# A change to a kernel

A Trainium2 kernel in Tile for eight cores. Each change is traced through the code before it is run; then its result is given, and at the end why.

## The inputs

From the reference program:

~~~python
kernel_name = 'mk_decoder_preln_d1_seqx_r4_683c66'
~~~

The reference program's inputs, by name, type and shape, before any split over the cores:

~~~text
x: bfloat16 [32, 128, 256]
ctx_1024: bfloat16 [32, 128, 256]
L0_attn_Wq: bfloat16 [256, 256]
L0_attn_bq: bfloat16 [256]
L0_attn_Wk: bfloat16 [256, 256]
L0_attn_bk: bfloat16 [256]
L0_attn_Wv: bfloat16 [256, 256]
L0_attn_bv: bfloat16 [256]
L0_attn_Wo: bfloat16 [256, 256]
L0_attn_bo: bfloat16 [256]
L0_xattn_Wq: bfloat16 [256, 256]
L0_xattn_Wk: bfloat16 [256, 256]
L0_xattn_Wv: bfloat16 [256, 256]
L0_ffn_w1_w: bfloat16 [1024, 256]
L0_ffn_w1_s: bfloat16 [1024]
L0_ffn_w2_w: bfloat16 [1024, 256]
L0_ffn_w2_s: bfloat16 [1024]
L0_ffn_h1_w: bfloat16 [1024, 1024]
L0_ffn_h1_s: bfloat16 [1024]
L0_ffn_h2_w: bfloat16 [1024, 1024]
L0_ffn_h2_s: bfloat16 [1024]
L0_ffn_w3_w: bfloat16 [256, 1024]
L0_ffn_w3_s: bfloat16 [256]
~~~

## The kernel

This version passes the check below. Parts that the changes do not touch are left out, as marked.

~~~python
from contextlib import ExitStack
from concourse import mybir
F32 = mybir.dt.float32
BF16 = mybir.dt.bfloat16
ACT = mybir.ActivationFunctionType
ALU = mybir.AluOpType
AX = mybir.AxisListType
ENG = mybir.EngineType
GROUPS = [list(range(8))]
EIGHT = ("core_a", "core_b", "hbm")
NB = 4
CARRY = 2
LOW, HIGH = 1e-20, 1e20
def input_shard_spec():
    rows = (EIGHT, None)
    vec = (EIGHT,)
    return {
        "x": (EIGHT, None, None),
        "ctx_1024": (EIGHT, None, None),
        "L0_ffn_w1_w": rows,
        "L0_ffn_w2_w": rows,
        "L0_ffn_h1_w": rows,
        "L0_ffn_h2_w": rows,
        "L0_ffn_w3_w": rows,
        "L0_ffn_w1_s": vec,
        "L0_ffn_w2_s": vec,
        "L0_ffn_h1_s": vec,
        "L0_ffn_h2_s": vec,
        "L0_ffn_w3_s": vec,
    }
ON_DVE = {
    ("aT", 2), ("aT", 3), ("cT", 1), ("cT", 2), ("fw", 0), ("fw", 2), ("kT", 1), ("kT", 2), ("q2", 1), ("q2", 2),
    ("v2", 1), ("xT1", 1), ("xT1", 2), "xWv",
}
MASKS = ["ddps", "dppp", "dppp", "dppp"]
X2_POOL = {0, 1}
GATE_POOL = {(0, 0), (0, 2), (1, 0), (1, 2)}
V_BIAS = ["e", "e", "e", "p"]
ODD_ACT = {0, 3}
SPLIT = {0}
SEQUENCE = [
    2, 4, 3, 0, 47, 48, 49, 5, 50, 1, 7, 6, 9, 51, 8, 119, 52, 53, 120, 121, 10, 188, 54, 122, 189, 58, 190, 55, 62,
    123, 191, 59, 56, 124, 63, 60, 112, 57, 40, 61, 13, 41, 192, 64, 125, 14, 65, 193, 113, 69, 130, 219, 66, 126,
    68, 70, 67, 42, 131, 71, 150, 44, 72, 19, 73, 74, 43, 75, 194, 81, 20, 127, 17, 76, 77, 195, 25, 18, 128, 11,
    196, 129, 15, 78, 12, 132, 16, 133, 21, 197, 136, 117, 45, 138, 22, 137, 26, 140, 46, 134, 79, 139, 199, 118,
    80, 198, 23, 135, 141, 30, 200, 82, 27, 24, 201, 83, 202, 142, 143, 84, 144, 250, 207, 114, 28, 145, 85, 181,
    146, 205, 86, 147, 87, 116, 115, 148, 251, 208, 182, 149, 88, 186, 203, 209, 206, 29, 151, 89, 187, 252, 152,
    204, 90, 183, 253, 153, 91, 254, 184, 255, 92, 154, 210, 211, 256, 155, 212, 257, 213, 93, 185, 156, 214, 258,
    31, 215, 95, 259, 157, 260, 94, 216, 158, 32, 159, 217, 98, 99, 96, 218, 160, 33, 261, 97, 220, 161, 289, 262,
    100, 221, 263, 101, 162, 102, 268, 103, 163, 34, 264, 222, 104, 269, 35, 164, 167, 223, 270, 36, 224, 265, 105,
    168, 225, 106, 166, 107, 266, 108, 165, 226, 267, 169, 109, 170, 227, 37, 171, 110, 228, 271, 172, 38, 111, 272,
    229, 173, 273, 279, 321, 275, 230, 274, 335, 174, 322, 324, 326, 276, 323, 336, 175, 277, 331, 39, 325, 337,
    327, 176, 280, 281, 338, 282, 332, 231, 278, 328, 329, 339, 333, 235, 330, 334, 283, 234, 344, 284, 177, 285,
    233, 340, 232, 178, 341, 286, 236, 237, 342, 287, 238, 343, 239, 345, 288, 240, 241, 346, 242, 347, 243, 290,
    348, 349, 244, 291, 245, 350, 292, 246, 351, 293, 294, 247, 295, 352, 248, 179, 296, 354, 249, 353, 297, 355,
    298, 180, 356, 299, 378, 300, 357, 379, 369, 380, 358, 374, 381, 370, 372, 411, 371, 375, 359, 373, 376, 412,
    364, 377, 413, 360, 365, 414, 367, 415, 361, 366, 407, 362, 416, 368, 301, 363, 417, 408, 419, 303, 418, 409,
    382, 410, 387, 423, 302, 424, 420, 304, 428, 421, 305, 429, 422, 425, 306, 307, 308, 388, 383, 384, 385, 309,
    389, 386, 310, 320, 390, 311, 426, 312, 430, 313, 391, 431, 314, 427, 315, 392, 316, 432, 438, 317, 393, 394,
    395, 318, 433, 396, 434, 319, 459, 463, 460, 451, 461, 464, 455, 462, 452, 435, 453, 456, 439, 457, 454, 440,
    465, 441, 466, 458, 472, 442, 473, 474, 397, 398, 399, 400, 467, 401, 468, 469, 470, 402, 471, 403, 436, 404,
    477, 405, 437, 478, 406, 443, 444, 475, 445, 482, 446, 476, 483, 447, 479, 480, 484, 481, 448, 485, 449, 492,
    486, 450, 487, 488, 493, 489, 494, 490, 495, 491, 496,
]
class Bank:
    def __init__(self, kind, dtype=F32):
        self.kind, self.dtype = kind, dtype
        self.rels, self.slot, self.t = 0, None, None
    def __getitem__(self, k):
        return self.t[k]
class Op:
    def __init__(self, eng, cost, fn, deps, acq, rel, table, rows):
        self.eng, self.cost, self.fn, self.deps = eng, cost, fn, deps
        self.acq, self.rel, self.table, self.rows = acq, rel, table, rows
        self.end, self.weight = None, 0.8 if rows else 1.0
class Clock:
    TICK, START = 8192 / 2.4, 8650
    def __init__(self):
        self.columns = [0.0] * 64
    def pace(self, t):
        k = min(int((t + self.START) / self.TICK), 63)
        if self.columns[k - 1] < 3060:
            return 1.625
        return 1.0 if self.columns[k - 2] >= 3060 else 0.8125
    def count(self, t0, t1, columns):
        for k in range(64):
            lo, hi = max(t0, k * self.TICK - self.START), min(t1, (k + 1) * self.TICK - self.START)
            if hi > lo:
                self.columns[k] += columns * (hi - lo) / (t1 - t0)
class Plan:
    KINDS = {"mm": (0, 1, 2, 3), "f": (2, 3, 0, 1), "s": (4, 5, 6, 7)}
    def __init__(self, idle):
        self.ops = []
        self.idle = idle
    def op(self, eng, cost, fn, deps=(), acq=(), rel=(), table=None, rows=False):
        o = Op(eng, cost, fn, [d for d in deps if d is not None], list(acq), list(rel), table, rows)
        for b in o.rel:
            b.rels += 1
        self.ops.append(o)
        return o
    def replay(self):
        free = list(range(8))
        for o in self.ops:
            for b in o.acq:
                b.slot = free.pop(0)
            o.fn()
            for b in o.rel:
                b.rels -= 1
                if b.rels == 0:
                    free.append(b.slot)
    def at(self, t):
        o = Op("X", 0, None, [], [], [], None, False)
        o.end = t
        return o
    def order(self, sequence):
        free = {e: 0.0 for e in ("PE", "ACT", "DVE", "POOL", "WIRE")}
        slot_free = [0.0] * 8
        table, rows = "exp", False
        s_left = sum(1 for o in self.ops if any(b.kind == "s" for b in o.acq))
        out, clock = [], Clock()
        for i in sequence:
            o = self.ops[i]
            t, pick = max(free[o.eng], self.after(o)), []
            for b in o.acq:
                allowed = self.KINDS[b.kind] + (self.KINDS["s"] if b.kind == "f" and s_left == 0 else ())
                pick.append(min((i for i in allowed if i not in pick), key=lambda i: slot_free[i]))
                t = max(t, slot_free[pick[-1]] + 190)
            assert t < float("inf"), "no bank"
            cost = o.cost
            if o.eng == "PE":
                begun = max(free["PE"], 700)
                pace = clock.pace(begun)
                n = int((t - begun - 50) / 107 if pace > 1.5 else (t - begun - 100) * 0.85 / 66)
                unused = [i for i in range(8) if slot_free[i] <= begun]
                if n > 0 and unused:
                    out.append(lambda n=n, i=unused[0]: self.idle(i, n))
                    clock.count(begun, begun + n * 66 * pace, n * 128)
                cost = o.cost * clock.pace(t)
                clock.count(t, t + cost, o.cost * 1.94 * o.weight)
                if o.rows != rows:
                    cost += 108
                rows = o.rows
            if o.table and o.table != table:
                cost += 1283
                table = o.table
            o.end = t + cost
            free[o.eng] = o.end
            for b, i in zip(o.acq, pick):
                b.slot, b.done = i, 0.0
                slot_free[i] = float("inf")
# ... lines 151 to 159 left out
    def after(o):
        t = 0.0
        for d in o.deps:
            if d.eng != o.eng:
                t = max(t, d.end + (0 if d.eng == "X" else 350 if d.eng == "WIRE" or o.eng == "WIRE" else 190))
            elif o.eng not in ("PE", "WIRE"):
                t = max(t, d.end + 125)
        return t
def kernel(tc, ins, outs):
# ... lines 169 to 172 left out
    def idle(slot, n):
        t = pp.tile([128, 512], F32, name="idle", tag=f"p{slot}", bufs=1)
        for _ in range(n):
            pe.matmul(t[:, 0:128], lhsT=zeros["w"][:], rhs=zeros["w"][:], start=True, stop=True)
    plan = Plan(idle)
    into = [plan]
    def op(*a, **k):
        return into[-1].op(*a, **k)
    with ExitStack() as stack:
# ... lines 182 to 184 left out
        def single(shape, dtype, name):
            return cp.tile(shape, dtype, name=name)
        def psum(b):
            n = 512 if b.dtype == F32 else 1024
            b.t = pp.tile([128, n], b.dtype, name=f"ps{b.slot}", tag=f"p{b.slot}", bufs=1)
        class Buf:
            def __init__(self, shape, dtype, name, bufs):
                self.args = (shape, dtype, name, bufs)
                self.t = None
            def __getitem__(self, k):
                if self.t is None:
                    shape, dtype, name, bufs = self.args
                    self.t = wp.tile(shape, dtype, name=name, bufs=bufs)
                return self.t[k]
# ... lines 199 to 217 left out
        def load_w(eng, n, t):
            wnat[n] = single([128, 2, 256], BF16, n)
            eng.dma_start(out=wnat[n][:], in_=ins["L0_" + n].rearrange("(m p) i -> p m i", p=128))
            came[n] = plan.at(t)
        def load_ffn(eng, n, p, when):
            t = single([p, ins["L0_ffn_" + n + "_w"].shape[1]], BF16, n + "n")
            s = single([p, 1], BF16, n + "s")
            eng.dma_start(out=t[:], in_=ins["L0_ffn_" + n + "_w"][:, :])
            eng.dma_start(out=s[:], in_=ins["L0_ffn_" + n + "_s"][:].unsqueeze(1))
            nat[n] = (t, s)
            came[n] = plan.at(when)
# ... lines 229 to 259 left out
        v1 = [single([128, 16, 17], BF16, f"v1_{b}") for b in range(NB)]
        v2 = [single([128, 16, 17], BF16, f"v2_{b}") for b in range(NB)]
        recs = single([128, NB, 16], F32, "recs")
        def mk_band():
            pool.memset(band[:], 0.0)
            pool.affine_select(out=band[:], in_=band[:], compare_op=ALU.not_equal, fill=1.0,
                               base=0, pattern=[[-32, 4], [-16, 2], [-1, 16]], channel_multiplier=1)
        def mk_par():
            dve.tensor_reduce(out=par[:], in_=band[:].rearrange("p j a d -> p a j d"), axis=AX.XY, op=ALU.add)
            dve.tensor_scalar(out=parq[:], in0=par[:], scalar1=0.25, scalar2=None, op0=ALU.mult)
        def mk_causal():
            pool.memset(causal[:], 1.0)
            pool.affine_select(out=causal[:], in_=causal[:], compare_op=ALU.is_ge, fill=0.0,
                               base=0, pattern=[[0, 4], [1, 128]], channel_multiplier=-1)
        def mk_ones():
            for t in v1 + v2:
                pool.memset(t[:, :, 16:17], 1.0)
            pool.memset(y[CARRY][:, 256:], 0.0)
# ... lines 278 to 282 left out
        def evac(key, n, dst, src, deps, rel, half=False):
            if key in ON_DVE:
                cost = (n / 1.92 if half else n / 0.96) + 66
                return op("DVE", cost, lambda: dve.tensor_copy(out=dst(), in_=src()), deps, rel=rel)
            return op("ACT", n / 1.2 + 51, lambda: act.copy(out=dst(), in_=src()), deps, rel=rel)
        def flat(t):
            return t.rearrange("p a b -> p (a b)")
        def prep(n, key):
            wT[n] = single([128, 2, 256], BF16, n + "T")
            b = Bank("mm", BF16)
            def mm():
                psum(b)
                for kb in range(2):
                    for mb in range(2):
                        c = kb * 256 + mb * 128
                        pe.transpose(b[:, c : c + 128], wnat[n][:, mb, kb * 128 : kb * 128 + 128], ident[:])
            t = op("PE", 264, mm, [came[n]], acq=[b])
            wready[n] = evac(key, 512, lambda: flat(wT[n][:]), lambda: b[:, 0:512], [t], [b], True)
# ... lines 301 to 321 left out
        def open_link():
            link["cc"] = stack.enter_context(
                tc.collective(replica_groups=GROUPS, shared_outs=[d for d, _ in shared], sems=len(shared) - 3))
        def send(i):
            cc = link["cc"]
            d, s = shared[i]
            inc = cc.remote_dma_broadcast_einops(d, s, remote_sem=cc.sems[i], repeat="R p f -> S p R f")
            cc.wait_inc(cc.sems[i], inc, acquire=[d])
        c_link = op("POOL", 200, open_link)
        def scaled(n, extra=None):
            t, s = nat[n]
            def f():
                if extra is None:
                    dve.tensor_scalar(out=t[:], in0=t[:], scalar1=s[:], scalar2=None, op0=ALU.mult)
                else:
                    dve.tensor_scalar(out=t[:], in0=t[:], scalar1=s[:], scalar2=extra, op0=ALU.mult, op1=ALU.mult)
            return t, op("DVE", 129 + t.shape[1] * 0.261, f, [came[n]])
        def ffn_weight(i):
            b = Bank("mm", BF16)
            if i == 0:
                srcs = [scaled("w1", 0.5), scaled("w2")]
                def mm():
                    psum(b)
                    for w, (o, _) in enumerate(srcs):
                        for kb in range(2):
                            c = (w * 2 + kb) * 128
                            pe.transpose(b[:, c : c + 128], o[:, kb * 128 : kb * 128 + 128], ident[:])
                cols, dst = 512, shared[0][1]
            else:
                srcs = [scaled(("h1", "h2", "w3")[i - 1])]
                p = 32 if i == 3 else 128
                cols, dst = 8 * p, shared[i][1]
                def mm():
                    psum(b)
                    for kb in range(8):
                        pe.transpose(b[:, kb * p : kb * p + p], srcs[0][0][:, kb * 128 : kb * 128 + 128], ident[0:p, 0:p])
            t = op("PE", (264, 528, 528, 200)[i], mm, [o for _, o in srcs], acq=[b])
            e = evac(("fw", i), cols, lambda: dst, lambda: b[:, 0:cols], [t], [b], True)
            g = op("POOL", 100, lambda: send(i), [e, c_link])
            landed.append(op("WIRE", cols * 5.69, lambda: None, [g]))
        x1 = single([128, NB, 256], F32, "x1")
        x2 = single([128, NB, 256], F32, "x2")
        kT = single([128, NB, 2, 2, 128], BF16, "kT")
        x3T = single([128, NB, 2, 128], BF16, "x3T")
        def heads(t):
            return t.rearrange("p (h d) -> p h d", h=16)
        def layernorm(src, deps, cost=323):
            st = Buf([128, 6], F32, "st", 4)
            mv = Buf([128, 2], F32, "mv", 4)
            ve = Buf([128, 1], F32, "ve", 4)
            rs = Buf([128, 1], F32, "rs", 4)
            xn = Buf([128, 256], BF16, "xn", 4)
            def stats():
                dve.bn_stats(out=st[:], in_=src)
            def aggr():
                dve.bn_aggr(out=mv[:], in_=st[:])
            def eps():
                dve.tensor_scalar(out=ve[:], in0=mv[:, 1:2], scalar1=1e-5, scalar2=None, op0=ALU.add)
            def rstd():
                pool.tensor_tensor(out=rs[:], in0=ve[:], in1=halfneg[:], op=ALU.pow)
            def norm():
                dve.tensor_scalar(out=xn[:], in0=src, scalar1=mv[:, 0:1], scalar2=rs[:],
                                  op0=ALU.subtract, op1=ALU.mult)
            a = op("DVE", 335, stats, deps)
            a = op("DVE", 75, aggr, [a])
            a = op("DVE", 70, eps, [a])
            r = op("POOL", 505, rstd, [a])
            return xn, op("DVE", cost, norm, [r])
        def flip(src, ready, dst, key):
            b = Bank("mm", BF16)
            def mm():
                psum(b)
                for kb in range(2):
                    pe.transpose(b[:, kb * 128 : kb * 128 + 128], src[:, kb * 128 : kb * 128 + 128], ident[:])
            t = op("PE", 130, mm, ready, acq=[b])
            return evac(key, 256, dst, lambda: b[:, 0:256], [t], [b], True)
        def tok_major(ps, xT, w, bi=None):
            for kb in range(2):
                pe.matmul(ps[:, 0:256], lhsT=xT[:, kb, :], rhs=wT[w][:, kb, :],
                          start=(kb == 0), stop=(kb == 1 and bi is None))
            if bi is not None:
                pe.matmul(ps[:, 0:256], lhsT=ones[:], rhs=bias[:, bi, :], start=False, stop=True)
        def chan_major(ps, col, xT, w, bi=None):
            for mb in range(2):
                dst = ps[:, col + mb * 128 : col + mb * 128 + 128]
                for kb in range(2):
                    pe.matmul(dst, lhsT=w(kb, mb), rhs=xT[:, kb, :],
                              start=(kb == 0), stop=(kb == 1 and bi is None))
                if bi is not None:
                    pe.matmul(dst, lhsT=bias[:, bi, mb * 128 : mb * 128 + 128], rhs=ones[:], start=False, stop=True)
        def plain(n):
            return lambda kb, mb: wT[n][:, kb, mb * 128 : mb * 128 + 128]
        def ctx_side(b):
            cT = Buf([128, 2, 128], BF16, "cT", 3)
            f = flip(ctx_bf[:, b, :], [came["ctx"]], lambda: flat(cT[:]), ("cT", b))
            bk, bv = Bank("mm"), Bank("mm")
            def mk():
                psum(bk)
                chan_major(bk, 0, cT, plain("xattn_Wk"))
            def even():
                (dve.tensor_scalar_mul if ("kT", b) in ON_DVE else act.mul)(flat(kT[:, b, 0]), bk[:, 0:256], 0.25)
            def odd():
                if ("kT1", b) in ON_DVE:
                    dve.tensor_scalar(out=flat(kT[:, b, 1]), in0=bk[:, 0:256], scalar1=parq[:, 1:2], scalar2=None, op0=ALU.mult)
                else:
                    act.mul(out=flat(kT[:, b, 1]), in_=bk[:, 0:256], mul=parq[:, 1:2])
            def mv():
                psum(bv)
                tok_major(bv, cT, "xattn_Wv")
            t = op("PE", 264, mk, [f, wready["xattn_Wk"]], acq=[bk])
            k = [op("DVE", 335, even, [t], rel=[bk]) if ("kT", b) in ON_DVE
                 else op("ACT", 264, even, [t], rel=[bk]),
                 op("DVE", 394, odd, [t, c_par], rel=[bk]) if ("kT1", b) in ON_DVE
                 else op("ACT", 357, odd, [t, c_par], rel=[bk])]
            t = op("PE", 264, mv, [f, wready["xattn_Wv"]], acq=[bv])
            v = evac(("v2", b), 256, lambda: v2[b][:, :, 0:16], lambda: heads(bv[:, 0:256]), [t, c_ones], [bv])
            return k, v
        def pv(pts, ready, extra, v):
            o = Bank("mm")
            def mm(j, first):
                def fn():
                    if first:
                        psum(o)
                    for blk in range(2):
                        for pr in range(2):
                            h, c = blk * 8 + j * 2 + pr, (blk * 2 + pr) * 128
                            pe.matmul(o[:, h * 17 : h * 17 + 17], lhsT=pts[j][:, c : c + 128],
                                      rhs=v[:, h, :], start=True, stop=True)
                return fn
            ts = []
            for i, j in enumerate(ready):
                ts.append(op("PE", 86, mm(j, i == 0), [ready[j], extra] + ts[-1:], acq=[o] if i == 0 else ()))
                ts[-1].weight = 0.42
            return o, ts[-1]
        def hv(o):
            return o[:, 0:272].rearrange("p (h e) -> p h e", e=17)
        def attn1(b):
            xn, r = layernorm(x_bf[:, b, :], [came["x"][b]], 256)
            xT = Buf([128, 2, 128], BF16, "xT", 4)
            f = flip(xn, [r], lambda: flat(xT[:]), ("xT1", b))
            sv = Bank("mm")
            e = Buf([128, 4, 128], BF16, "e", 2)
            qk = Buf([128, 4, 128], BF16, "qk", 3)
            qm = Buf([128, 2, 128], BF16, "qm", 3)
            def mv():
                psum(sv)
                tok_major(sv, xT, "attn_Wv", 2 if V_BIAS[b] == "e" else None)
            def vadd(eng, src):
                return lambda: eng.tensor_tensor(out=v1[b][:, :, 0:16], in0=heads(src()), in1=heads(bv[:]), op=ALU.add)
            ph = []
            for blks in [(0,), (1,)] if b in SPLIT else [(0, 1)]:
                n, q = len(blks), Bank("mm")
                part = slice(blks[0], 4, 1 if n == 2 else 2)
                qpart = slice(blks[0], blks[0] + n)
                def mqk(q=q, blks=blks):
                    psum(q)
                    for i, (w, bi) in enumerate((("attn_Wq", 0), ("attn_Wk", 1))):
                        for m, blk in enumerate(blks):
                            c = (i * len(blks) + m) * 128
                            for kb in range(2):
                                pe.matmul(q[:, c : c + 128], lhsT=plain(w)(kb, blk), rhs=xT[:, kb, :], start=(kb == 0), stop=False)
                            pe.matmul(q[:, c : c + 128], lhsT=bias[:, bi, blk * 128 : blk * 128 + 128], rhs=ones[:],
                                      start=False, stop=True)
                def ex(q=q, n=n, part=part):
                    act.activation(out=e[:, part, :], in_=q[:, 0 : n * 256].rearrange("p (a b) -> p a b", b=128),
                                   func=ACT.Exp, bias=minus[:])
                def phi(q=q, n=n, part=part):
                    dve.scalar_tensor_tensor(out=qk[:, part, :], in0=e[:, part, :], scalar=1.0,
                                             in1=q[:, 0 : n * 256].rearrange("p (a b) -> p a b", b=128),
                                             op0=ALU.min, op1=ALU.max)
                def odd(qpart=qpart):
                    if b in ODD_ACT:
                        act.mul(out=qm[:, qpart, :], in_=qk[:, qpart, :], mul=par[:, 1:2])
                    else:
                        dve.tensor_scalar(out=qm[:, qpart, :], in0=qk[:, qpart, :], scalar1=par[:, 1:2],
                                          scalar2=None, op0=ALU.mult)
                t = op("PE", 396 * n, mqk, [f, wready["attn_Wq"], wready["attn_Wk"], came["bias"]], acq=[q])
                x = op("ACT", n * 256 / 1.2 + 144, ex, [t], table="exp")
                u = op("DVE", n * 256 / 0.96 + 68, phi, [x], rel=[q])
                ph.append(op("ACT", n * 107 + 186, odd, [u, c_par]) if b in ODD_ACT
                          else op("DVE", n * 35 + 127, odd, [u, c_par]))
            t = op("PE", 393 if V_BIAS[b] == "e" else 264, mv, [f, wready["attn_Wv"]], acq=[sv])
            if V_BIAS[b] == "e":
                vr = evac(("v1", b), 256, lambda: v1[b][:, :, 0:16], lambda: heads(sv[:, 0:256]), [t, c_ones], [sv])
            elif V_BIAS[b] == "v":
                vr = op("DVE", 335, vadd(dve, lambda: sv[:, 0:256]), [t, c_ones, came["bo"]], rel=[sv])
            else:
                vb = Buf([128, 256], BF16, "vb", 2)
                vr = evac(("v1", b), 256, lambda: vb[:], lambda: sv[:, 0:256], [t], [sv])
                vr = op("POOL", 623, vadd(pool, lambda: vb[:]), [vr, c_ones, came["bo"]])
            sb = [Bank("s") for j in range(4)]
            def ms(blk):
                def fn():
                    for p in range(2):
                        for j in range(4):
                            if blk == 0 and p == 0:
                                psum(sb[j])
                            g = slice(32 * j, 32 * j + (32 if p else 16))
                            c = (blk * 2 + p) * 128
                            pe.matmul(sb[j][:, c : c + 128], lhsT=qk[g, 2 + blk, :],
                                      rhs=qm[g, blk, :] if p else qk[g, blk, :], start=True, stop=True)
                return fn
            t = op("PE", 132, ms(0), [ph[0]], acq=sb, rows=True)
            t = op("PE", 132, ms(1), [t, ph[-1]], rows=True)
            pts = [Buf([128, 4, 128], BF16, "pt", 12) for j in range(4)]
            def on_dve(j):
                return lambda: dve.tensor_tensor(out=flat(pts[j][:]), in0=sb[j][:], in1=flat(causal[:]), op=ALU.mult)
            def on_act(j):
                return lambda: act.copy(out=flat(pts[j][:]), in_=sb[j][:])
            def on_sbuf(j):
                return lambda: dve.tensor_tensor(out=flat(pts[j][:]), in0=flat(pts[j][:]), in1=flat(causal[:]), op=ALU.mult)
            def on_pool(j):
                return lambda: pool.affine_select(out=pts[j][:], in_=pts[j][:], compare_op=ALU.is_ge, fill=0.0,
                                                  base=0, pattern=[[0, 4], [1, 128]], channel_multiplier=-1)
            done = {}
            for how in "pds":
                for j in range(4):
                    if MASKS[b][j] != how:
                        continue
                    if how == "d":
                        done[j] = op("DVE", 602, on_dve(j), [t, c_causal], rel=[sb[j]])
                        continue
                    c = op("ACT", 478, on_act(j), [t], rel=[sb[j]])
                    if how == "p":
                        done[j] = op("POOL", 579, on_pool(j), [c])
                    else:
                        done[j] = op("DVE", 335, on_sbuf(j), [c, c_causal])
            ranks = sorted(range(4), key=lambda j: "dps".index(MASKS[b][j]))
            done = {j: done[j] for j in ranks}
            class Flat:
                def __init__(self, p):
                    self.p = p
                def __getitem__(self, k):
                    return flat(self.p[:])[k]
            o, t = pv([Flat(p) for p in pts], done, vr, v1[b])
            den = Buf([128, 16, 1], F32, "den", 2)
            rec = Buf([128, 16, 1], F32, "rec", 2)
            ao = Buf([128, 256], BF16, "ao", 3)
            def floor():
                dve.tensor_scalar(out=den[:], in0=hv(o)[:, :, 16:17], scalar1=1e-6, scalar2=None, op0=ALU.add)
            def inv():
                dve.reciprocal(out=rec[:], in_=den[:])
            def norm():
                dve.tensor_tensor(out=heads(ao[:]), in0=hv(o)[:, :, 0:16],
                                  in1=rec[:].broadcast_to([128, 16, 16]), op=ALU.mult)
            n = op("DVE", 81, floor, [t])
            n = op("DVE", 169, inv, [n])
            n = op("DVE", 335, norm, [n], rel=[o])
            aT = Buf([128, 2, 128], BF16, "aT", 3)
            f = flip(ao, [n], lambda: flat(aT[:]), ("aT", b))
            w = Bank("mm")
            def mo():
                psum(w)
                tok_major(w, aT, "attn_Wo")
            xr = op("POOL", 623, lambda: pool.tensor_tensor(out=x1[:, b, :], in0=x_bf[:, b, :], in1=bo[:], op=ALU.add),
                    [r, came["bo"]])
            t = op("PE", 264, mo, [f, wready["attn_Wo"]], acq=[w])
            return op("DVE", 335, lambda: dve.tensor_tensor(out=x1[:, b, :], in0=w[:, 0:256], in1=x1[:, b, :], op=ALU.add),
                      [t, xr], rel=[w])
        summed = []
        def plain_scores(b, q, deps):
            ab = [Bank("s") for j in range(4)]
            pts = [Buf([128, 512], BF16, "pt2", 8) for j in range(4)]
            def scores():
                for s in range(4):
                    for j in range(4):
                        if s == 0:
                            psum(ab[j])
                        g = slice(32 * j, 32 * j + (32 if s % 2 else 16))
                        pe.matmul(ab[j][:, s * 128 : s * 128 + 128], lhsT=kT[g, b, s % 2, s // 2, :],
                                  rhs=q[g, s // 2, :], start=True, stop=True)
            def ex(j):
                return lambda: act.activation(out=pts[j][:], in_=ab[j][:], func=ACT.Exp)
            u = op("PE", 264, scores, deps, acq=ab, rows=True)
            return pts, {j: op("ACT", 478, ex(j), [u], rel=[ab[j]], table="exp") for j in range(4)}
        def shifted_scores(esel, negm):
            def f(b, q, deps):
                sb = [Bank("s") for j in range(4)]
                def ml(blk):
                    def fn():
                        for p in range(2):
                            for j in range(4):
                                if blk == 0 and p == 0:
                                    psum(sb[j])
                                g = slice(32 * j, 32 * j + (32 if p else 16))
                                c = (blk * 2 + p) * 128
                                pe.matmul(sb[j][:, c : c + 128], lhsT=q[g, blk, :], rhs=kT[g, b, p, blk, :], start=True, stop=True)
                    return fn
                t = op("PE", 132, ml(0), deps, acq=sb, rows=True)
                t = op("PE", 132, ml(1), [t], rows=True)
                ab = [Bank("s") for j in range(4)]
                pts = [Buf([128, 512], BF16, "pt2", 8) for j in range(4)]
                def cross(js, nm):
                    rows = slice(32 * js[0], 32 * js[-1] + 32)
                    def mx(j):
                        return lambda: dve.tensor_reduce(out=nm[:, j, 0:4], in_=sb[j][:].rearrange("p (s k) -> p s k", s=4),
                                                         axis=AX.X, op=ALU.max, negate=True)
                    tb = Bank("mm", BF16)
                    nmT = Buf([128, 128], BF16, "nmT", 3)
                    def mt():
                        psum(tb)
                        pe.transpose(tb[:, 0:128], flat(nm[:]), ident[:])
                    def scores():
                        for s in range(4):
                            for j in js:
                                if s == 0:
                                    psum(ab[j])
                                g = slice(32 * j, 32 * j + (32 if s % 2 else 16))
                                pe.matmul(ab[j][:, s * 128 : s * 128 + 128], lhsT=kT[g, b, s % 2, s // 2, :],
                                          rhs=q[g, s // 2, :], start=(s == 0), stop=False)
                    def shift():
                        for s in range(4):
                            for j in js:
                                g = slice(32 * j, 32 * j + 32)
                                pe.matmul(ab[j][:, s * 128 : s * 128 + 128], lhsT=esel[g, s, :], rhs=nmT[g, :],
                                          start=False, stop=(s == 3))
                    def ex(j):
                        return lambda: act.activation(out=pts[j][:], in_=ab[j][:], func=ACT.Exp)
                    m = [op("DVE", 598, mx(j), [t], rel=[sb[j]]) for j in js]
                    u = op("PE", 66, mt, m, acq=[tb])
                    nr = evac(("nmT", b), 128, lambda: nmT[rows, :], lambda: tb[rows, 0:128], [u], [tb], True)
                    u = op("PE", 264, scores, m, acq=[ab[j] for j in js], rows=True)
                    u = op("PE", 264, shift, [u, nr], rows=True)
                    return {j: op("ACT", 478, ex(j), [u], rel=[ab[j]], table="exp") for j in js}
                return pts, cross((0, 1, 2, 3), negm)
            return f
        def attn2(b, ready, kr, vr, scores):
            xn, r = layernorm(x1[:, b, :], [ready])
            xT = Buf([128, 2, 128], BF16, "xT", 4)
            f = flip(xn, [r], lambda: flat(xT[:]), ("xT2", b))
            qb = Bank("mm")
            q = Buf([128, 2, 128], BF16, "q2", 3)
            def mq():
                psum(qb)
                chan_major(qb, 0, xT, plain("xattn_Wq"))
            t = op("PE", 264, mq, [f, wready["xattn_Wq"]], acq=[qb])
            qr = evac(("q2", b), 256, lambda: flat(q[:]), lambda: qb[:, 0:256], [t], [qb])
            pts, done = scores(b, q, [qr] + kr)
            o, t = pv(pts, done, vr, v2[b])
            rec = recs[:, b, :].unsqueeze(2)
            ao = Buf([128, 256], F32, "ao2", 2)
            def inv():
                dve.reciprocal(out=rec, in_=hv(o)[:, :, 16:17])
            def norm():
                dve.tensor_tensor(out=heads(ao[:]), in0=hv(o)[:, :, 0:16],
                                  in1=rec.broadcast_to([128, 16, 16]), op=ALU.mult)
            def add():
                eng = pool if b in X2_POOL else dve
                eng.tensor_tensor(out=x2[:, b, :], in0=ao[:], in1=x1[:, b, :], op=ALU.add)
            n = op("DVE", 165, inv, [t])
            summed.append(n)
            n = op("DVE", 335, norm, [n], rel=[o])
            n = (op("POOL", 650, add, [n]) if b in X2_POOL
                 else op("DVE", 335, add, [n]))
            xn, r = layernorm(x2[:, b, :], [n])
            return flip(xn, [r], lambda: flat(x3T[:, b]), ("x3T", b))
        outv = out.rearrange("(r b) s d -> b s r d", r=8)
        hidden = [[single([128, 8, 128], BF16, f"h{n}{b}") for n in "AB"] for b in range(2)]
        def ffn(b, ready, yb, last, sent):
            hA, hB = hidden[b % 2]
            hC = hA
            def silu(m0):
                ps = Bank("f")
                g = Buf([128, 2, 128], F32, "g", 3)
                t = Buf([128, 2, 128], F32, "t", 3)
                def mm():
                    psum(ps)
                    for i in range(2):
                        for w in range(2):
                            c = (w * 2 + i) * 128
                            for kb in range(2):
                                pe.matmul(ps[:, c : c + 128], lhsT=fa[:, m0 + i, w, kb, :], rhs=x3T[:, b, kb, :],
                                          start=(kb == 0), stop=(kb == 1))
                def half():
                    dve.scalar_tensor_tensor(out=flat(t[:]), in0=flat(g[:]), scalar=1.0, in1=ps[:, 0:256],
                                             op0=ALU.add, op1=ALU.mult)
                def gate():
                    dve.tensor_tensor(out=flat(hA[:, m0 : m0 + 2, :]), in0=ps[:, 256:512], in1=flat(t[:]), op=ALU.mult)
                def up():
                    act.copy(out=flat(u[:]), in_=ps[:, 256:512])
                def gate_pool():
                    pool.tensor_tensor(out=flat(hA[:, m0 : m0 + 2, :]), in0=flat(u[:]), in1=flat(t[:]), op=ALU.mult)
                a = op("PE", 528, mm, [ready, landed[0]], acq=[ps])
                h = op("ACT", 264, lambda: act.activation(out=flat(g[:]), in_=ps[:, 0:256], func=ACT.Tanh), [a])
                h = op("DVE", 335, half, [h], rel=[ps])
                if (b, m0) in GATE_POOL:
                    u = Buf([128, 2, 128], F32, "u", 3)
                    c = op("ACT", 264, up, [a], rel=[ps])
                    return op("POOL", 650, gate_pool, [h, c])
                return op("DVE", 335, gate, [h], rel=[ps])
            def layer(wa, src, deps, dst, there):
                done = []
                for m0 in (0, 4):
                    ps = Bank("f")
                    def mm(k0, ps=ps, m0=m0):
                        def fn():
                            if k0 == 0:
                                psum(ps)
                            for i in range(4):
                                for kb in (k0, k0 + 1):
                                    pe.matmul(ps[:, i * 128 : i * 128 + 128], lhsT=wa[:, m0 + i, kb, :], rhs=src[:, kb, :],
                                              start=(kb == 0 and i == 0), stop=(kb == 7 and i == 3))
                        return fn
                    def gelu(ps=ps, m0=m0):
                        act.activation(out=flat(dst[:, m0 : m0 + 4, :]), in_=ps[:], func=ACT.Gelu)
                    t = None
                    for i in range(4):
                        t = op("PE", 528, mm(2 * i), [t, deps[i], there], acq=[ps] if i == 0 else ())
                    done.append(op("ACT", 478, gelu, [t], rel=[ps], table="gelu"))
                return [done[0], done[0], done[1], done[1]]
            d = [silu(m0) for m0 in range(0, 8, 2)]
            d = layer(h1a, hA, d, hB, landed[1])
            d = layer(h2a, hB, d, hC, landed[2])
            for i, (c0, c1) in enumerate(last):
                ps = Bank("f")
                def mm(k0, k1, ps=ps, c0=c0, c1=c1):
                    def fn():
                        if k0 == 0:
                            psum(ps)
                        for kb in range(k0, k1):
                            pe.matmul(ps[:, 0 : c1 - c0], lhsT=hC[:, kb, :], rhs=w3a[:, c0 // 32 : c1 // 32, kb, :],
                                      start=(kb == 0), stop=(kb == 7))
                    return fn
                def add(ps=ps, c0=c0, c1=c1):
                    dve.tensor_tensor(out=yb[:, c0:c1], in0=ps[:, 0 : c1 - c0], in1=x2[:, b, c0:c1], op=ALU.add)
# ... lines 747 to 751 left out
        def check():
            low = wp.tile([128, NB, 16], F32, name="low", bufs=1)
            both = wp.tile([128, NB, 16], F32, name="both", bufs=1)
            dve.tensor_scalar(out=flat(low[:]), in0=flat(recs[:]), scalar1=LOW, scalar2=None, op0=ALU.is_ge)
            dve.scalar_tensor_tensor(out=flat(both[:]), in0=flat(recs[:]), scalar=HIGH, in1=flat(low[:]),
                                     op0=ALU.is_le, op1=ALU.mult)
            dve.tensor_reduce(out=y[CARRY][:, 256:257], in_=flat(both[:]), axis=AX.X, op=ALU.min)
        def verdict(arrived):
            ok = Buf([128, 1], BF16, "ok", 1)
            ps = Bank("f")
            safe = single([1, 1], mybir.dt.int32, "safe")
            def least():
                dve.tensor_reduce(out=ok[:], in_=every[CARRY][:, :, 256], axis=AX.X, op=ALU.min)
            def total():
                psum(ps)
                pe.matmul(ps[0:1, 0:1], lhsT=ok[:], rhs=ones[:, 0:1], start=True, stop=True)
            def keep():
                dve.tensor_copy(out=safe[:], in_=ps[0:1, 0:1])
# ... lines 770 to 777 left out
        prep("xattn_Wk", "xWk")
        prep("xattn_Wv", "xWv")
        prep("xattn_Wq", "xWq")
        for i in range(4):
# ... lines 782 to 789 left out
            def sent(i, n, t):
                def give():
                    send(4 + b + i)
                    if b < NB - 1 or i == 1:
                        sp.dma_start(out=outv[b], in_=every[b][:, :, 0:256])
                g = op("POOL", 100, give, [t] + before[-1:] + ([checked] if b == CARRY else []))
                before.append(g)
                w = op("WIRE", n * 5.69, lambda: None, [g])
                w
                if b == CARRY:
                    verdict(w)
# ... lines 801 to 828 left out
~~~

## The check

Each version is built for the chip and then run in the instruction-level simulator with its race detector on. The run must end, and the outputs must be finite and agree with the reference within bounds. A version can fail by a data race, a semaphore race, a deadlock, NaN or inf, wrong values, a read of memory that it has not written, or a refusal by the build. The simulator fills memory that was never written with NaN and refuses most reads of bytes that still belong to an earlier tile. Tile gives a tile its slot at its first write; tiles of one tag take their slots in the order in which the code first writes them, while other ready work may be reordered; a deadlock over slots is found when the kernel is built. The race detector takes semaphore waits and drains, with what follows from them, as order. Queue order serves between TensorE's matmuls and transposes, except in the row-tile case below; on another engine it does not order a compute instruction's write after an earlier compute instruction's read, whatever the distance. It also counts as data races, when nothing orders them, two engines on one PSUM bank and 32-partition quadrant, reads included; two matmuls from different row tiles of one tiling mode into one bank and quadrant; and two Pool instructions in which different Q7 cores both read or both write the same 16 partitions, the cores being counted from each operand's start partition. A wait on an engine's compute instruction covers its earlier compute instructions. Most reads of SBUF or PSUM bytes last written under another tensor's name are refused, padding included.

## Change 1, to the kernel above

~~~diff
--- before.py
+++ after.py
@@ -29,38 +29,37 @@
         "L0_ffn_w3_s": vec,
     }
 ON_DVE = {
-    ("aT", 2), ("aT", 3), ("cT", 1), ("cT", 2), ("fw", 0), ("fw", 2), ("kT", 1), ("kT", 2), ("q2", 1), ("q2", 2),
-    ("v2", 1), ("xT1", 1), ("xT1", 2), "xWv",
+    ("cT", 3), ("fw", 2), ("fw", 3), ("kT1", 3), ("x3T", 0), ("xT1", 2), ("xT2", 2), "Wv",
 }
-MASKS = ["ddps", "dppp", "dppp", "dppp"]
-X2_POOL = {0, 1}
-GATE_POOL = {(0, 0), (0, 2), (1, 0), (1, 2)}
-V_BIAS = ["e", "e", "e", "p"]
-ODD_ACT = {0, 3}
+MASKS = ["ddsp", "dddp", "dddp", "ddpp"]
+X2_POOL = {0, 2, 3}
+GATE_POOL = set()
+V_BIAS = ["e", "v", "v", "v"]
+ODD_ACT = {1, 2, 3}
 SPLIT = {0}
 SEQUENCE = [
-    2, 4, 3, 0, 47, 48, 49, 5, 50, 1, 7, 6, 9, 51, 8, 119, 52, 53, 120, 121, 10, 188, 54, 122, 189, 58, 190, 55, 62,
-    123, 191, 59, 56, 124, 63, 60, 112, 57, 40, 61, 13, 41, 192, 64, 125, 14, 65, 193, 113, 69, 130, 219, 66, 126,
-    68, 70, 67, 42, 131, 71, 150, 44, 72, 19, 73, 74, 43, 75, 194, 81, 20, 127, 17, 76, 77, 195, 25, 18, 128, 11,
-    196, 129, 15, 78, 12, 132, 16, 133, 21, 197, 136, 117, 45, 138, 22, 137, 26, 140, 46, 134, 79, 139, 199, 118,
-    80, 198, 23, 135, 141, 30, 200, 82, 27, 24, 201, 83, 202, 142, 143, 84, 144, 250, 207, 114, 28, 145, 85, 181,
-    146, 205, 86, 147, 87, 116, 115, 148, 251, 208, 182, 149, 88, 186, 203, 209, 206, 29, 151, 89, 187, 252, 152,
-    204, 90, 183, 253, 153, 91, 254, 184, 255, 92, 154, 210, 211, 256, 155, 212, 257, 213, 93, 185, 156, 214, 258,
-    31, 215, 95, 259, 157, 260, 94, 216, 158, 32, 159, 217, 98, 99, 96, 218, 160, 33, 261, 97, 220, 161, 289, 262,
-    100, 221, 263, 101, 162, 102, 268, 103, 163, 34, 264, 222, 104, 269, 35, 164, 167, 223, 270, 36, 224, 265, 105,
-    168, 225, 106, 166, 107, 266, 108, 165, 226, 267, 169, 109, 170, 227, 37, 171, 110, 228, 271, 172, 38, 111, 272,
-    229, 173, 273, 279, 321, 275, 230, 274, 335, 174, 322, 324, 326, 276, 323, 336, 175, 277, 331, 39, 325, 337,
-    327, 176, 280, 281, 338, 282, 332, 231, 278, 328, 329, 339, 333, 235, 330, 334, 283, 234, 344, 284, 177, 285,
-    233, 340, 232, 178, 341, 286, 236, 237, 342, 287, 238, 343, 239, 345, 288, 240, 241, 346, 242, 347, 243, 290,
-    348, 349, 244, 291, 245, 350, 292, 246, 351, 293, 294, 247, 295, 352, 248, 179, 296, 354, 249, 353, 297, 355,
-    298, 180, 356, 299, 378, 300, 357, 379, 369, 380, 358, 374, 381, 370, 372, 411, 371, 375, 359, 373, 376, 412,
-    364, 377, 413, 360, 365, 414, 367, 415, 361, 366, 407, 362, 416, 368, 301, 363, 417, 408, 419, 303, 418, 409,
-    382, 410, 387, 423, 302, 424, 420, 304, 428, 421, 305, 429, 422, 425, 306, 307, 308, 388, 383, 384, 385, 309,
-    389, 386, 310, 320, 390, 311, 426, 312, 430, 313, 391, 431, 314, 427, 315, 392, 316, 432, 438, 317, 393, 394,
-    395, 318, 433, 396, 434, 319, 459, 463, 460, 451, 461, 464, 455, 462, 452, 435, 453, 456, 439, 457, 454, 440,
-    465, 441, 466, 458, 472, 442, 473, 474, 397, 398, 399, 400, 467, 401, 468, 469, 470, 402, 471, 403, 436, 404,
-    477, 405, 437, 478, 406, 443, 444, 475, 445, 482, 446, 476, 483, 447, 479, 480, 484, 481, 448, 485, 449, 492,
-    486, 450, 487, 488, 493, 489, 494, 490, 495, 491, 496,
+    2, 4, 3, 0, 47, 48, 49, 5, 50, 1, 7, 6, 9, 51, 8, 119, 52, 53, 120, 121, 186, 54, 122, 10, 58, 187, 55, 62, 123,
+    59, 188, 56, 124, 63, 189, 60, 125, 179, 112, 57, 180, 61, 246, 64, 113, 247, 65, 126, 190, 66, 69, 148, 130,
+    68, 215, 127, 191, 40, 192, 70, 67, 128, 72, 73, 41, 81, 74, 71, 15, 129, 20, 11, 25, 75, 132, 12, 76, 133, 77,
+    134, 137, 26, 16, 78, 135, 138, 27, 79, 193, 131, 136, 80, 17, 28, 82, 253, 18, 29, 45, 83, 194, 254, 13, 84,
+    139, 140, 46, 255, 141, 142, 85, 195, 14, 256, 197, 143, 86, 42, 198, 196, 87, 114, 257, 44, 144, 199, 283, 43,
+    258, 145, 115, 200, 88, 259, 146, 204, 116, 89, 260, 90, 203, 147, 201, 91, 205, 149, 92, 206, 202, 207, 150,
+    261, 208, 93, 30, 209, 151, 96, 264, 210, 117, 152, 211, 94, 153, 265, 154, 97, 212, 98, 262, 95, 213, 214, 19,
+    99, 155, 263, 100, 101, 21, 102, 118, 216, 103, 22, 266, 267, 217, 184, 270, 23, 272, 104, 31, 268, 24, 218,
+    156, 271, 251, 105, 157, 252, 219, 269, 106, 158, 220, 185, 107, 273, 248, 159, 108, 181, 249, 250, 274, 182,
+    221, 160, 109, 183, 275, 276, 163, 222, 277, 110, 278, 161, 111, 223, 279, 327, 224, 164, 280, 225, 32, 328,
+    315, 226, 329, 319, 33, 316, 330, 162, 34, 323, 317, 320, 281, 318, 227, 324, 321, 282, 336, 231, 322, 325, 331,
+    229, 326, 228, 165, 166, 167, 35, 168, 332, 230, 169, 36, 170, 333, 171, 334, 172, 284, 37, 335, 173, 337, 38,
+    174, 285, 175, 338, 286, 339, 39, 176, 287, 232, 288, 177, 340, 233, 346, 289, 178, 347, 290, 348, 291, 349,
+    292, 234, 235, 293, 350, 236, 360, 237, 294, 364, 361, 238, 341, 362, 365, 342, 363, 366, 343, 367, 356, 239,
+    344, 240, 357, 241, 242, 368, 358, 345, 295, 243, 369, 351, 359, 296, 370, 244, 377, 371, 352, 378, 245, 353,
+    298, 379, 354, 297, 397, 355, 299, 401, 398, 380, 399, 402, 405, 403, 381, 372, 404, 400, 373, 413, 406, 374,
+    407, 375, 408, 414, 376, 300, 301, 302, 303, 387, 304, 314, 388, 305, 389, 306, 390, 409, 307, 391, 382, 308,
+    410, 309, 310, 383, 411, 418, 412, 311, 419, 415, 420, 421, 312, 384, 422, 385, 313, 445, 386, 449, 446, 441,
+    447, 450, 392, 451, 442, 393, 452, 443, 453, 448, 444, 416, 454, 394, 462, 455, 417, 395, 463, 456, 396, 464,
+    465, 423, 466, 457, 458, 459, 460, 428, 461, 429, 467, 430, 431, 424, 432, 425, 426, 472, 427, 473, 433, 434,
+    468, 435, 469, 436, 470, 437, 474, 471, 475, 482, 476, 477, 438, 439, 440, 478, 483, 479, 484, 480, 485, 481,
+    486,
 ]
 class Bank:
     def __init__(self, kind, dtype=F32):
~~~

### Trace

1. Diff, in order.
   - `ON_DVE`: moves evacuations between ACT and DVE: cT, fw, kT, kT1, x3T, xT1, xT2, q2, v2, aT and weight preps, out of PSUM tags p0 to p7.
   - `MASKS`: mask engine per score bank, tiles `pt`.
   - `X2_POOL`: engine of the `x2` add.
   - `GATE_POOL`: emptied, so `u` and `gate_pool` vanish.
   - `V_BIAS`: b=1..3 become "v", so `vb` vanishes and `bv` is added on DVE.
   - `ODD_ACT`: engine writing `qm`.
   - `SEQUENCE`: the emission order of all ops, hence the first-write order of every `Buf` tag and every bank tag.

2. Does the op count still match? Masks cost 1 op for d, 2 for p or s. Before: 6+7+7+7=27; after: 6+5+5+6=22, so -5. "p" to "v" in `V_BIAS` gives -1. Four pool gates lose `up`, giving -4. 497-10=487, and the list ends at 486. The numbering is consistent.

3. Numbering from the printed code. ctx_side(0) is 40-46 and attn1(0) 47-83 (its `stats` is 47). attn2 has 28 ops: 84-111. ctx_side(1) is 112-118, attn1(1) 119-150, attn2(1) 151-178, ctx_side(2) 179-185, attn1(2) 186-217, attn2(2) 218-245, ctx_side(3) 246-252, attn1(3) 253-285, attn2(3) 286-313, check 314. ffn(0) is 315-355, ffn(1) 356-396, ffn(2) with verdict 397-440, ffn(3) 441-486. The ends agree with the list. `ffn` and `order` are partly left out; nothing below rests on their unseen lines.

4. Are the new engine choices legal? `vadd(dve, ...)` reads one PSUM operand (`sv`) and `bv` from SBUF. The Trainium skill allows VectorE one tensor input from PSUM, so this is legal; `came["bo"]` is in its deps as in the "p" form. `("kT1", 3)` reads `bk` and `parq[:, 1:2]`, after `c_par`. `x3T`, `xT2` and `fw` copies go PSUM to SBUF. The `x2` add on Pool takes only SBUF tiles (`ao2`, `x1`), which respects the ban on GPSIMD in PSUM. With bias "v", `tok_major` gets `bi=None` and stops at kb=1, so that group closes properly.

5. Two engines on one bank: for kT of b=3, `even` runs on ACT and `odd` on DVE. Both read `bk`. The instructions go through tile accesses and Tile orders same-bank pairs of two engines, so no bank conflict follows.

6. Is shared storage overwritten too early in ffn? `hC = hA`, and ffn(2) shares hidden[0] with ffn(0). ffn(0)'s last matmuls 351, 352 are emitted before ffn(2)'s first gate writes 404, 400. ffn(1)'s 392, 393 precede ffn(3)'s first gate 452 ("392, 451, 442, 393, 452"). Closed. gelu 391 writes hC after 372-375 and 377-380 have read hA. Closed as well.

7. Rotating tags, by first write.
   - `xT` (4): 53, 125, 192, 259, then 90; the readers of 53's tile are 54, 58, 62, all earlier. 157, 224, 292 follow readers 126/130, 193/197, 260/264.
   - `xn` (4): 51, 123, 190, 257, then 88; reader 52 is earlier.
   - `mv` and `rs` (4): the fifth group starts at 84, after 51.
   - `e` (2): b=2 at 194 comes after 56, 60; b=3 at 261 after 128.
   - `qk` (3): 262 after 64, 65. `q2` (3): 294 after 93. `pt` (12): b=3's tiles come after 72-75.
   All of these find their old readers already emitted.

8. `cT`: `Buf([128, 2, 128], BF16, "cT", 3)`, four tiles in three slots. The writes are the flip evacuations 41 (b=0), 113 (b=1), 180 (b=2), 247 (b=3). The new list reads "125, 179, 112, 57, 180, 61, 246, 64, 113, 247, ..., 40, 192, 70, 67, 128, 72, 73, 41". So 180, 113 and 247 fill the three slots, and 41 is the fourth first write. The previous list had 41, 113, 251, 182, with b=0's readers 42 and 45 before the fourth.

9. When can a slot be freed for 41? b=2's tile is read by `mk` 181 and `mv` 184; b=1's by 114 and 117; b=3's by 248 and 251. Positions: 114 after "87", 117 after "210", 184 after "217", 251 after "271", 248 and 181 around "108". All stand after 41. Every slot therefore waits for work emitted later.

10. Could that later work be pulled ahead? The question is whether those readers depend on 41. Each acquires an "mm" bank, from slots 0 to 3 only, with bufs=1 per tag, in code order. Op 40's bank is released only by 41, so every later tile on that tag waits on 41. Op 42 (`mk`, b=0) and 45 (`mv`, b=0) read b=0's cT, and their banks sit in the same tags ahead of 181 and 184. Further on, 93 needs kT from 43 and 44, and 98-101 (pv, b=0) take another mm bank, also ahead of 184 and 181. `order` picks the least `slot_free`, so acquisitions rotate over the four tags.

11. For a slot to come free, one b needs both of its readers on tags with no blocked tile ahead. For b=1 the readers are 114 (emitted just after 42, behind 40 and 45) and 117, after many more acquisitions. For b=2 and b=3 the last reader, 181 or 248, comes after 98 and after dozens of tiles. Exact bank numbers cannot be formed by hand, so this part is strong but not exact: four blocked tiles (40, 42, 45, 98) lie in a rotation over four tags.

12. Weighing: operands, op count, gating and the other tags close. The remaining place is `cT`: 41 waits for a slot, the slot waits for `mk` and `mv` of another b, and those wait for banks that are returned only through 41. A cycle over slots is found while building, before any value exists. The forecast is a deadlock.

Verdict before the run: it deadlocks (chance of passing: 9 in 100).

### Result

The version deadlocked.

~~~text
concourse.bass_interp.DeadlockException: Deadlock detected!
Tile cT_444 (needed by I-445, InstTensorCopy from kernel.py::286) is waiting for a slot of tag 'cT' (without tag= or offset=, a tile's tag is its name) of pool 'work' (bufs=3); all of that tag's slots are held by cT_357, cT_375, cT_377.
Tile ps1_455 (needed by I-456, InstMatmult from kernel.py::297) is waiting for a slot of tag 'p1' of pool 'ps' (bufs=1); all of that tag's slots are held by ps1_418.
If the tiles on a line above must be live at the same time, raise bufs= for their tag or give some of them another tag.
Core 0, ins I-457, InstMatmult from kernel.py::297 deadlocked waiting for instruction I-456, InstMatmult from kernel.py::297 to start in instruction I-457
Core 0, ins I-458, InstMatmult from kernel.py::297 deadlocked waiting for instruction I-456, InstMatmult from kernel.py::297 to start in instruction I-458
Core 0, ins I-461, InstActivation from kernel.py::493 deadlocked waiting for instruction I-445, InstTensorCopy from kernel.py::286 to start in instruction I-461
Core 0, ins I-466, InstMatmult from kernel.py::297 deadlocked waiting for instruction I-465, InstMatmult from kernels/tile
~~~

## Trying a fix

Steps 8 to 10 found it: cT_444, wanted by copy I-445, is the fourth tile of tag 'cT' with bufs=3, while cT_357, cT_375 and cT_377 hold the slots. The wait for ps1_418 on p1 is the bank side. A repair must supply a fourth slot.

~~~diff
--- before.py
+++ after.py
@@ -412,5 +412,5 @@
             return lambda kb, mb: wT[n][:, kb, mb * 128 : mb * 128 + 128]
         def ctx_side(b):
-            cT = Buf([128, 2, 128], BF16, "cT", 3)
+            cT = Buf([128, 2, 128], BF16, "cT", 4)
             f = flip(ctx_bf[:, b, :], [came["ctx"]], lambda: flat(cT[:]), ("cT", b))
             bk, bv = Bank("mm"), Bank("mm")
~~~

With four slots none of 41, 113, 180 and 247 waits for a reader emitted later, so the bank of 40 is returned. The extra slot takes 512 bytes per partition, against 4096 freed by the vanished `u` and `vb`. The other printed tags, among them `ao`, `aT`, `den`, `rec`, `pt2`, `ao2`, `g` and `t`, have their old readers emitted in time. Left-out lines and a race hidden by the deadlock remain the risk. Chance of passing: 90 in 100.

The patched version passed the check.

The run confirms that a fourth `cT` slot suffices for the check; the patched version was not run on a chip. The patch cures the fault and undoes no part of the change. It costs 512 bytes per partition. The sentence "A repair must supply a fourth slot" is too strong: another place would be `SEQUENCE`, with 246 and 247 moved behind 42, so that b=0's readers come before the fourth write; no run tested that.

## Why change 1 failed

A tile's slot comes free only after its last use, and the message lists three tiles of `cT` that still hold theirs. Before the change, b=0's readers 42 and 45 came ahead of the fourth first write of `cT`, so three slots were enough. The new `SEQUENCE` puts every reader behind it. Those readers are PE work that needs PSUM banks, and copy 41 keeps the bank of op 40 while it waits; the message shows PE work waiting for `ps1_418`. Four slots for four tiles end the dependence on that order.

On a chip. The build stops while the instructions are being ordered, so no program exists and nothing reaches a chip.

The trace in hindsight. The forecast was right, and by the real cause. Steps 8 and 9 decided it, and their recounted positions agree. The passing run, which changed only the slots of `cT`, bears this out.

Step 11 is loose in "four blocked tiles (40, 42, 45, 98)": op 40's tile has its bank and holds it, and only the other three wait to be written. The message adds one not listed, likely op 15's transposes on `p1`.

The result settles the doubt in step 11 about a favourable bank assignment: the build stopped, at `p1`. Steps 10 and 11 leaned on `order`, partly left out, and on a rotation that was not computed. Step 3's split of `ffn` rests partly on left-out lines, and step 6 uses those numbers, so step 3's "nothing below rests on their unseen lines" is false.

To carry over. When an emission order changes and a tag has fewer slots than tiles, list the tag's first writes in the new order; at each write that exceeds the slots, check whether all readers of some tile that holds a slot are already emitted. If they are not, check whether they can still run while the copy waits, given the PSUM bank that it keeps; it is a deadlock only if they cannot.
